# A change to a kernel

A Trainium2 kernel in raw Bass. Each change is traced through the code before it is run; then its result is given, and at the end why.

## The inputs

From the reference program:

~~~python
kernel_name = 'mk_vit_tower_d2_tok_img256_r4_281842'
~~~

The reference program's inputs, by name, type and shape:

~~~text
x: float32 [16, 64, 128, 64]
L0_tok_W: float32 [64, 1152]
L0_attn_qkv_w: float32 [192, 64]
L0_attn_qkv_b: float32 [192]
L0_attn_proj_w: float32 [64, 64]
L0_attn_proj_b: float32 [64]
L0_attn_bias_table: float32 [104]
L0_ffn_route_id: int32 [64]
L0_ffn_Wi: float32 [128, 64]
L0_ffn_bi: float32 [128]
L0_ffn_Wr: float32 [2, 16, 128, 128]
L0_ffn_br: float32 [2, 16, 128]
L0_ffn_Ws: float32 [2, 1, 128, 128]
L0_ffn_bs: float32 [2, 1, 128]
L0_ffn_Wo: float32 [64, 128]
L0_ffn_bo: float32 [64]
L1_attn_qkv_w: float32 [192, 64]
L1_attn_proj_w: float32 [64, 64]
L1_attn_proj_b: float32 [64]
L1_ffn_Wg: float32 [64, 8]
L1_ffn_bg: float32 [8]
L1_ffn_W1: float32 [8, 64, 128]
L1_ffn_b1: float32 [8, 128]
L1_ffn_W2: float32 [8, 128, 64]
L1_ffn_b2: float32 [8, 64]
~~~

## The kernel

This version passes the check below. Parts that the changes do not touch are left out, as marked.

~~~python
from contextlib import ExitStack
import concourse.bass as bass
from concourse import mybir
F32 = mybir.dt.float32
BF16 = mybir.dt.bfloat16
I32 = mybir.dt.int32
ALU = mybir.AluOpType
ACT = mybir.ActivationFunctionType
AX = mybir.AxisListType
B, C, T, V_LEN = 16, 64, 128, 64
N_TOK = 1024
P = 128
JT = N_TOK // P
H, HD = 8, 8
HID = 128
E = 8
G = 4
EPS = 1e-5
PARTS = 3
PROD = PARTS * PARTS * HD
WINDOW = 7
K_MAX = 96
K_NAT = 96
K_ALL = K_MAX + PARTS
UNITS = 16
HEAD_GROUPS = [(0, 1, 2, 3, 4, 5, 6, 7)]
ROWS_H = 0
HEADS = 4
SUPER = 32
SUPERS = 4
N_ACC = SUPERS // 2
LEAD = 14
TURN = 23
SIDE_TILES = 4
TILES = 8
ATTN = SUPERS * SUPER
DMA_QK = (PARTS + 1) * PARTS * 16
DMA_MAX = HEADS * 16
N_TILES = 2 * B * ATTN
FAR = 2.0 ** 100
SIDE_BANKS = {
# ... lines 42 to 45 left out
class Lin:
    def __init__(self, k, c):
        self.k, self.c = k, c
    def __add__(self, n):
        return Lin(self.k + n.k, self.c + n.c) if isinstance(n, Lin) else Lin(self.k, self.c + n)
    __radd__ = __add__
    def __sub__(self, n):
        return self + (-n)
    def __mul__(self, n):
        return Lin(self.k * n, self.c * n)
    __rmul__ = __mul__
def side_parts(stages):
    for name, b, *more in stages:
        n = {"RL": 8 * PARTS, "SCR": 1 + PARTS}.get(name, max(len(SIDE_BANKS.get(name, ())), 1))
        for k in range(n):
            yield (name, b, k, k == n - 1, *more)
def buffer_of(a, b):
    if isinstance(b, int):
        if (a, b) == (0, 0):
            return 1
        if (a, b) == (1, B - 1):
            return 0
    return a
def loads_before(a, b):
    if isinstance(b, int):
        if (a, b) == (0, 0):
            return 0
        if (a, b) == (1, B - 1):
            return b
    return b - 1 if a == 0 else b + 1
def tiles_before_free(a, b):
    if a == 0:
        return 0 if isinstance(b, int) and b == 0 else (2 * b - 2) * ATTN
    return 2 * b * ATTN if isinstance(b, int) and b == B - 1 else (2 * b + 1) * ATTN
def side_schedule(r, f1, f2, f3, first=False, last=False):
    at = {n: [] for n in range(2 * ATTN)}
    def put(n, name, b, *more, every=2):
        for k, part in enumerate(side_parts([(name, b, *more)])):
            at[n + every * k].append(part)
    def middle_of(b, n):
        for dn, name, *more in ((0, "CT"), (5, "OTR"), (8, "PROJ", 0), (13, "LN1", "a"),
                                (20, "LN2", "a"), (21, "BO"), (29, "TR", "a"), (33, "H1"), (38, "L0"),
                                (44, "L1"), (49, "WO"), (56, "LN1", "1"), (62, "LN2", "1"),
                                (71, "TR", "1"), (77, "QK", 1), (80, "QV", 1)):
            put(n + dn, name, b, *more)
    def short_middle_of(b, n):
        for dn, name, *more in ((0, "CT"), (4, "OTR"), (6, "PROJ", 0), (8, "LN1", "a"),
                                (12, "LN2", "a"), (12, "BO"), (18, "TR", "a"), (20, "H1"), (22, "L0"),
                                (26, "L1"), (30, "WO"), (32, "LN1", "1"), (36, "LN2", "1"),
                                (42, "TR", "1"), (44, "QK", 1), (46, "QV", 1), (54, "SCR", 1),
                                (54, "VC", 1), (58, "RL", 1)):
            put(n + dn, name, b, *more, every=0 if name in ("SCR", "RL") else 2)
    if first:
        put(0, "ZK", 1)
        short_middle_of(r, 4)
        put(72, "HO0", r + 1)
    else:
        put(2, "SCR", r, 1)
# ... lines 104 to 120 left out
        put(85, "OUT", r - 1)
    if f2:
        put(78, "TOKA", r + 2)
        put(83, "LX", r + 2, 1)
        put(97, "TOKB", r + 2)
        put(102, "TOKC", r + 2)
        put(105, "LN1", r + 2, "0")
        put(114, "LN2", r + 2, "0")
        put(123, "TR", r + 2, "0")
        put(127, "QK", r + 2, 0)
        put(131, "QV", r + 2, 0)
        put(134, "VC", r + 2, 0)
        put(139, "SCR", r + 2, 0)
        put(147, "RL", r + 2, 0, every=1)
        put(232, "HO0", r + 2)
    if f3:
        put(96, "WCL", r + 1)
        put(121, "WCA", r + 1)
        if last:
            put(130, "ZK", 0)
            short_middle_of(r + 1, 135)
        else:
            middle_of(r + 1, 133)
    put(156, "HO1", r)
    for q in range(2 * SUPERS):
        put(SUPER * q + TURN, "TN", q + 1)
    for parts in at.values():
        banks = [bk for x in parts if x[0] in SIDE_BANKS for bk in SIDE_BANKS[x[0]][x[2]]]
        assert len(banks) == len(set(banks)), parts
    return at
def program_phases():
    start = [("TOKA", 0), ("TOKB", 0), ("TOKC", 0), ("LN1", 0, "0"), ("LN2", 0, "0"), ("TR", 0, "0"),
             ("QK", 0, 0), ("QV", 0, 0), ("LX", 1, 0), ("TOKA", 1), ("SCR", 0, 0), ("VC", 0, 0), ("LX", 1, 1),
             ("RL", 0, 0), ("HO0", 0), ("TOKB", 1), ("TOKC", 1), ("LN1", 1, "0"), ("LN2", 1, "0")]
    first = {n: [] for n in range(ATTN)}
    for n, *stages in ((2, ("TR", 1, "0")), (5, ("QK", 1, 0)), (9, ("QV", 1, 0)),
                       (13, ("VC", 1, 0)), (14, ("SCR", 1, 0)), (26, ("RL", 1, 0)), (56, ("WCL", 0)),
                       (80, ("WCA", 0))):
        for k, part in enumerate(side_parts(stages)):
            first[n + (1 if part[0] == "RL" else 2) * k].append(part)
    first[-1] = list(side_parts([("TN", 0)]))
    for q in range(SUPERS):
        first[SUPER * q + TURN] += side_parts([("TN", q + 1)])
    ending = side_schedule(B - 1, True, False, False)
    last = {n: [] for n in range(ATTN)}
    end = []
    for n in sorted(ending):
        for x in ending[n]:
            if x[0] in ("SCR", "VC", "RL") or x[0] == "TN" and n >= TURN + SUPER * (SUPERS - 1):
                continue
            if n < ATTN:
                last[n].append(x)
            else:
                end.append(x)
    f1 = side_schedule(B, True, False, False)
    end += [x for n in sorted(f1) for x in f1[n] if x[0] not in ("SCR", "VC", "RL", "HO1", "TN")]
    return [
        ("serial", None, 0, list(side_parts(start))),
        ("first", None, 0, first),
        ("pair", 0, ATTN, side_schedule(0, False, True, True, first=True)),
        ("pair", 1, 3 * ATTN, side_schedule(1, True, True, True)),
        *(("pair", r, ATTN + 2 * ATTN * r, side_schedule(r, True, True, True)) for r in range(2, B - 2)),
        ("pair", B - 2, ATTN + 2 * ATTN * (B - 2), side_schedule(B - 2, True, False, True, last=True)),
        ("last", None, ATTN * (2 * B - 1), last),
        ("serial", None, 0, end),
    ]
LOOP_FROM, LOOP_TO = 2, B - 2
def side_counts(side, before):
    found, now = {}, dict(before)
    steps = side if isinstance(side, dict) else {0: side}
    for s in sorted(steps):
        for n, (name, _, k, is_last, *_) in enumerate(steps[s]):
            found[s, n] = dict(now)
            if is_last:
                now[name] = now.get(name, 0) + 1
            if name in SIDE_BANKS:
                for bk in SIDE_BANKS[name][k]:
                    now[f"bank{bk}"] = now.get(f"bank{bk}", 0) + 1
    return found, now
NAMES = ["LX", "TOKA", "TOKB", "TOKC", "LN1", "LN2", "TR", "QK", "QV", "SCR", "VC", "RL", "HO0", "HO1",
# ... lines 201 to 205 left out
        side = phase[3]
# ... lines 207 to 218 left out
    def take(bank, use):
        prev, last[bank] = last[bank], use
        order.remove(bank)
        order.append(bank)
        return bank, prev
    for kind, _, n0, side in program_phases():
# ... lines 225 to 232 left out
                    bank, prev = take(max(order, key=lambda k: held[k] > tile), ("side", len(side_at)))
# ... lines 234 to 241 left out
TILE_BANK, TILE_PREV, SIDE_AT, SIDE_PREV = score_ring()
# ... lines 243 to 255 left out
def before_phase(kind, it):
    if kind == "first":
        return None
    if kind == "last":
        return 1, B - 2
    return (0, 0) if isinstance(it, int) and it == 0 else (1, it - 1)
def tower_kernel(nc, x, w_dft, dft, const, onehot, qk_w, v_w, pw, qk_scale, wi, routed, shared, wo, bo,
                 table, route, wg, w1, b2, w2, out):
    with ExitStack() as ctx:
        def sb(name, shape, dt=F32):
            return ctx.enter_context(nc.sbuf_tensor(name, shape, dt))
        def bank(name):
            return ctx.enter_context(nc.psum_tensor(name, [P, 512], F32))
        def sem(name):
            return ctx.enter_context(nc.semaphore(name))
        QA = [sb(f"q_rows{a}", [K_ALL, H, N_TOK], BF16) for a in (0, 1)]
        KA = [sb(f"k_rows{a}", [K_ALL, H, N_TOK], BF16) for a in (0, 1)]
        VZ = [sb(f"v_padded{a}", [P, JT, H, 32]) for a in (0, 1)]
# ... lines 274 to 286 left out
        XT = sb("ln_rows", [P, 512])
        Vn = sb("v_natural", [P, JT, 64])
        rec = sb("reciprocals", [P, 2, 4, H])
        OT = sb("attn_or_mask_rows", [P, 512])
        MTf = OT
        WC = sb("group_weights", [P, G, 2, HID + 1])
        WS = sb("shared_weights", [P, 2, HID + 1])
        HE = sb("hidden", [P, E, N_TOK])
        AB, QF = HE[:, 4, :], HE[:, 5, :]
        PT = HE[:, 6:8, :].rearrange("p e n -> p (e n)").bitcast(BF16)[:, 0:PARTS * N_TOK]\
# ... lines 297 to 303 left out
        CT = sb("const", [P, P + 200])
# ... lines 305 to 311 left out
        WQK = [sb(f"w_qk{a}", [P, P]) for a in (0, 1)]
        WV = [sb(f"w_v{a}", [P, 64]) for a in (0, 1)]
        WP = [sb(f"w_proj{a}", [P, 64]) for a in (0, 1)]
# ... lines 315 to 321 left out
        MS = sb("mask_far", [P, E, HID], BF16)
        WI = sb("w_in", [P, HID])
        WO = sb("w_out", [P, 64])
        bob = sb("b_out", [P, 64])
        WG = sb("w_gate", [P, E])
# ... lines 327 to 332 left out
        scr = [nc.dram_tensor(f"q_scratch{a}", (PARTS, 64, N_TOK), BF16, kind="Internal").ap()
               for a in (0, 1)]
        scr_k = [nc.dram_tensor(f"k_scratch{a}", (H, PARTS, HD, N_TOK), BF16, kind="Internal").ap()
                 for a in (0, 1)]
        NAT = [bank("nat0"), bank("nat1"), bank("nat2")]
        four = ctx.enter_context(nc.psum_tensor("side_st", [P, 2048], F32))
        side_pair, score_pair = four[:, 0:1024], four[:, 1024:2048]
        RING = [four[:, 512 * k:512 * k + 512] for k in (1, 2, 3)]
        ACC = bank("acc")
        SIDE = [four[:, 0:512], RING[0]]
        s_dft = sem("dft_in")
        s_rows = [sem("onehot_rows0"), sem("onehot_rows1")]
        s_rest, s_late = sem("late_weights"), sem("late_shared")
        s_dma, s_dve, s_pool, s_pe, s_act = (sem(n) for n in
                                             ("set_dma", "set_dve", "set_pool", "set_pe", "set_act"))
        nat_ready, nat_free, negm_ready = sem("nat_ready"), sem("nat_free"), sem("negm_ready")
        mchain, parts_ready, keys_clear = sem("mchain"), sem("parts_ready"), sem("keys_clear")
        maxrow_in = [sem("maxrow_in0"), sem("maxrow_in1")]
        st_ready, exp_done, pv_done = sem("st_ready"), sem("exp_done"), sem("pv_done")
# ... lines 352 to 361 left out
        bo_done, hid_ready, wc_in, wc_ready = sem("bo_done"), sem("hid_ready"), sem("wc_in"), sem("wc_ready")
# ... lines 363 to 367 left out
        PHASES = counted_phases()
        block = ctx.enter_context(nc.Block())
        def counter(reg):
            def at(n):
                if isinstance(n, Lin):
                    if n.k:
                        assert n.k * LOOP_FROM + n.c > 0 and n.k > 0, (n.k, n.c)
                        return reg[0] * n.k + n.c
                    n = n.c
                return max(n, 0)
            return at
        def run_phases(eng, reg, body):
            for kind, it, n0, side, found in PHASES:
                if kind == "loop":
                    with eng.Fori(LOOP_FROM, LOOP_TO) as r:
                        reg[0] = r
                        body("pair", it, n0, side, found)
                else:
                    body(kind, it, n0, side, found)
        def over(n, d):
            return Lin(n.k // d, n.c // d) if isinstance(n, Lin) else n // d
        def n_tiles(kind):
            return 2 * ATTN if kind == "pair" else ATTN
        def vc_index(a, b):
            if a == 1:
                return 2 * b + 3 if isinstance(b, Lin) or b < B - 1 else 2 * b + 2
            return 2 * b if isinstance(b, Lin) or b > 0 else 1
        HALVES = (slice(0, 64), slice(64, P))
        ON = sq
        N_SET = {}
# ... lines 398 to 402 left out
        SET_DVE, SET_POOL, SET_PE, SET_ACT = 13, 8, 2, 0
        SET_WF, SET_BIAS, LATE = 3, 9, 8
        @block.sync
        def _(eng):
            reg = [None]
            at = counter(reg)
            def alone(_):
                eng.sem_inc(sp_passed, 1)
            def load(dst, src, done=s_dma):
                eng.dma_start(dst, src).then_inc(done, 16)
                N_SET[done] = N_SET.get(done, 0) + 16
            def load_x(b, half):
                item = x[b if isinstance(b, int) else reg[0] * b.k + b.c]
                for hh in range(2):
                    eng.dma_start((x_first if (b, half) == (0, 1) else xt)[64 * hh:64 * hh + 64, :, :],
                                  item.rearrange("c (m h j) v -> c m h (j v)", h=2, j=4)
                                  [:, 8 * half:8 * half + 8, hh]).then_inc(x_in, 16)
                if half == 0:
                    for hh in range(2):
                        eng.dma_start(xe[64 * hh:64 * hh + 64, :], item[:, T - 1, :]).then_inc(edge_in, 16)
# ... lines 423 to 455 left out
            def onehot_rows(a):
                for i in range(PARTS):
                    row = PROD + WINDOW * i
                    load(QA[a][row:row + WINDOW, :, :],
                         hot[0:WINDOW, :].unsqueeze(1).to_broadcast([WINDOW, H, N_TOK]), s_rows[a])
                    load(KA[a][row:row + WINDOW, :, :],
                         bias_parts[:, i, :].unsqueeze(1).to_broadcast([WINDOW, H, N_TOK]), s_rows[a])
            def late_loads():
                for half in twice:
                    load(B2[half.start + E:half.start + 2 * E, :], b2[0:E], s_rest)
                    for a in (0, 1):
                        for c in range(HEADS):
                            for g in range(2):
                                row, head = half.start + HD * (2 * c + g), HD * (HEADS * g + c)
                                load(WP[a][row:row + HD, :], pw[a, head:head + HD], s_rest)
                for e in range(E):
                    load(b1[:, e:e + 1], w1[64, e].unsqueeze(1), s_rest)
                load(routes[:, :], route.unsqueeze(0), s_rest)
            eng.wait_ge(s_dve, SET_BIAS)
            eng.wait_ge(s_pool, SET_POOL)
            onehot_rows(1)
            def max_dma(kind, it, q, n):
                a, b, g, half = super_of(kind, it, q)
                alone(eng.wait_ge(side_free[1], n["bank1"] + 1))
                for hh in range(HEADS):
                    eng.dma_start(QA[buffer_of(a, b)][K_MAX:K_ALL, HEADS * g + hh, half * 512:half * 512 + 512],
                                  mrow[4 * PARTS * hh:4 * PARTS * hh + 4 * PARTS, q % 2, :])\
                        .then_inc(maxrow_in[q % 2], 16)
            def side_stage(stage, n, tile=0):
                name, b, k, _, *more = stage
                if name in ("RL", "SCR") and tile:
                    alone(eng.wait_ge(st_ready, tile))
                if name == "LX":
                    half = more[0]
                    alone(eng.wait_ge(x_used, at(2 * b + half)))
                    load_x(b, half)
                elif name == "SCR":
                    u = buffer_of(more[0], b)
                    if k == 0:
                        alone(eng.wait_ge(split_p, at(4 * (n["SCR"] + 1))))
                        for g in range(2):
                            alone(eng.wait_ge(qk_in[u][g], at(DMA_QK * loads_before(more[0], b))))
                        eng.dma_start(scr[u].rearrange("i p n -> p i n"), PT[0:64, :, :]).then_inc(scr_out, 16)
                    else:
                        eng.dma_start(scr_k[u][:, k - 1], PT[64:P, k - 1, :]).then_inc(scr_out, 16)
                elif name == "RL":
                    a = more[0]
                    u = buffer_of(a, b)
                    if k == 0:
                        alone(eng.wait_ge(scr_out, at(16 * (1 + PARTS) * (n["RL"] + 1))))
                        alone(eng.wait_ge(st_ready, at(tiles_before_free(a, b))))
                        if a == 1 and b in (0, B - 1):
                            alone(eng.wait_ge(keys_clear, 1 if b == 0 else 2))
                    i, j = k // (PARTS + 1) % PARTS, k % (PARTS + 1)
                    g = k // (PARTS * (PARTS + 1))
                    heads = slice(HEADS * g, HEADS * g + HEADS)
                    if j < PARTS:
                        row = PARTS * HD * i + HD * j
                        eng.dma_start(QA[u][row:row + HD, heads, :],
                                      scr[u][i, 0:64, :].rearrange("(h d) n -> d h n", d=HD)[:, heads, :])\
                            .then_inc(qk_in[u][g], 16)
                    else:
                        eng.dma_start(KA[u][PARTS * HD * i:PARTS * HD * (i + 1), heads, :],
                                      scr_k[u][heads].rearrange("h j d n -> (j d) h n")).then_inc(qk_in[u][g], 16)
                elif name == "WCL":
                    if b == 0:
                        eng.wait_ge(s_rest, N_SET[s_rest])
                    alone(eng.wait_ge(hid_ready, at(6 * b)))
                    for g in range(G):
                        idx = b * G + g if isinstance(b, int) else reg[0] * (b.k * G) + (b.c * G + g)
                        e = eng.value_load(routes[0:1, bass.ds(idx, 1)], min_val=0, max_val=15)
                        eng.dma_start(WC[:, g, :, :], routed[bass.ds(e, 1)].squeeze(0)).then_inc(wc_in, 16)
                elif name == "OUT":
                    item = b if isinstance(b, int) else reg[0] * b.k + b.c
                    alone(eng.wait_ge(out_ready, at(b + 1)))
                    eng.dma_start(out[item].rearrange("(p j) d -> p j d", j=JT), ot[:, :, :])\
                        .then_inc(out_dma, 16)
            def body(kind, it, n0, side, found):
# ... lines 534 to 540 left out
                for n in sorted(side):
                    for k, stage in enumerate(side[n]):
                        if stage[0] == "TN":
                            max_dma(kind, it, stage[1], found[n, k])
                        else:
                            side_stage(stage, found[n, k],
                                       n0 + n if kind == "first" or kind == "pair" and 0 < it < B - 2 else 0)
            run_phases(eng, reg, body)
            alone(eng.wait_ge(out_dma, at(16 * B)))
        @block.tensor
        def _(eng):
            reg = [None]
            at = counter(reg)
            eng.wait_ge(s_dft, 48)
            for part, w in enumerate((w_low, HE[0:18, 0:2, :])):
# ... lines 556 to 560 left out
                mm.then_inc(s_pe, 1)
            eng.wait_ge(s_dma, N_SET[s_dma])
            for a in range(2):
                mm = eng.matmul(NAT[a][0:WINDOW, :], T3[:, :], prob[0:WINDOW, a, :], start=True, stop=True)
                mm.then_inc(s_pe, 1)
            eng.wait_ge(s_dve, SET_WF)
            def bank_wait(prev):
                if prev is not None:
                    by, value = prev
                    if by == "tile":
                        eng.wait_ge(exp_done, value + 1)
                    elif by == "side":
                        eng.wait_ge(side_free[1], value + 1)
                    else:
                        eng.wait_ge(he_ready, value)
            def side_bank(n, k, use=0, passed=None):
                eng.wait_ge(side_free[k], at(n[f"bank{k}"] + use))
                if passed is not None:
                    eng.sem_inc(passed, 1)
                if k == 0:
                    return SIDE[0]
                bank_wait(SIDE_PREV[n["bank1"] + use])
                return RING[SIDE_AT[n["bank1"] + use]]
            def natural(n, rows, w, cols):
                both = side_bank(n, 0), side_bank(n, 1)
                for j in range(4):
                    for par, half in enumerate(HALVES):
                        mm = eng.matmul(both[par][:, j * cols:j * cols + cols], rows[half, j * P:j * P + P],
                                        w[half, :], start=(j == 0), stop=True, skip_group_check=True)
                        if j == 3:
                            mm.then_inc(side_full[par], 1)
            def tok_block(n, dst, cols, rhs):
                for j in range(4):
                    mm = eng.matmul(dst[:, 0:cols], Wf[:, j, :, :].rearrange("p a o -> p (a o)"), rhs(j),
                                    start=(j == 0), stop=(j == 3))
                return mm
            def side_stage(stage, n, tile, slot):
                name, b, k, is_last, *more = stage
                if name in ("TOKA", "TOKB"):
# ... lines 600 to 716 left out
                elif name == "OUT":
# ... lines 718 to 722 left out
                    mm.then_inc(side_full[0], 1)
            def turn(n0, q, n):
                eng.wait_ge(parts_ready, over(n0, SUPER) + q + 1)
                eng.matmul(side_bank(n, 1)[:, 0:P], mpart[:, q % 2, :], ident_b[:, :], start=True, stop=True)\
                    .then_inc(side_full[1], 1)
            def nat(kind, it, n0, m):
                q, j = m // SUPER, m % SUPER
                a, b, g, half = super_of(kind, it, q)
                u = buffer_of(a, b)
                if q % SUPERS == 0 and j == 0:
                    if a == 0 and b < 2:
                        eng.wait_ge(s_rows[u], 2 * PARTS * 16)
                    eng.wait_ge(qk_in[u][0], at(DMA_QK * (loads_before(a, b) + 1)))
                if q % SUPERS == 1 and j == 0:
                    eng.wait_ge(qk_in[u][1], at(DMA_QK * (loads_before(a, b) + 1)))
                use = n0 + m
                eng.wait_ge(nat_free, at(use - len(NAT) + 1))
                h, c, kh = HEADS * g + j // 8, half * 512 + j % 8 // 2 * P, j % 2
                eng.matmul(NAT[use % len(NAT)][:, :], QA[u][0:K_NAT, h, c:c + P],
                           KA[u][0:K_NAT, h, kh * 512:kh * 512 + 512], start=True, stop=True)\
                    .then_inc(nat_ready, 1)
            def scores(kind, it, n0, n):
                q, i = n // SUPER, n % SUPER
                a, b, g, half = super_of(kind, it, q)
                u = buffer_of(a, b)
                if i == 0:
                    eng.wait_ge(maxrow_in[q % 2], at(DMA_MAX * (over(n0, 2 * SUPER) + q // 2 + 1)))
                bank_wait(TILE_PREV[n0 + n])
                t, h = i // HEADS, HEADS * g + i % HEADS
                eng.matmul(RING[TILE_BANK[n0 + n]][:, :], KA[u][0:K_ALL, h, t * P:t * P + P],
                           QA[u][0:K_ALL, h, half * 512:half * 512 + 512], start=True, stop=True)\
                    .then_inc(st_ready, 1)
            def pv(a, b, g, n0, first_tile):
                t = first_tile % SUPER // HEADS
# ... lines 757 to 767 left out
                mm.then_inc(pv_done, 1)
            def body(kind, it, n0, side, found):
                if kind == "serial":
                    for k, stage in enumerate(side):
                        side_stage(stage, found[0, k], N_TILES, 0)
                    return
                if kind == "first":
                    eng.wait_ge(s_dve, SET_DVE)
                    eng.wait_ge(s_pool, SET_POOL)
                    for m in range(SUPER + LEAD):
                        if m == SUPER + LEAD - SUPER + TURN:
                            turn(n0, 0, found[-1, 0])
                        nat(kind, it, n0, m)
                for n in range(n_tiles(kind)):
                    if kind == "first" and n == LATE:
                        eng.wait_ge(s_rest, N_SET[s_rest])
                    for k, stage in enumerate(side[n]):
                        if stage[0] == "TN":
                            turn(n0, stage[1], found[n, k])
                        else:
                            side_stage(stage, found[n, k], n0 + n, n)
                    ahead = n + SUPER + LEAD
                    q = ahead // SUPER
                    two_banks = TILE_PREV[n0 + n] == ("tile", n0 + n - 2)
                    scores_first = n % HEADS >= 2 or not two_banks
                    if scores_first:
                        scores(kind, it, n0, n)
                    if kind != "last" or q < SUPERS:
# ... lines 796 to 809 left out
        def _(eng):
            reg = [None]
            at = counter(reg)
            eng.wait_ge(s_dma, N_SET[s_dma])
            def full(n, k, use=0):
                eng.wait_ge(side_full[k], at(n[f"bank{k}"] + use + 1))
                return SIDE[0] if k == 0 else RING[SIDE_AT[n["bank1"] + use]]
            by_patch = AB[:, :].rearrange("p (j v n) -> p j v n", j=JT, n=2)
            def by_parity(tile, par):
                return tile.rearrange("p (j a q) -> p a j q", j=4, a=2)[:, par]
            def half_patches(bk, half):
                v = bk[:, :].rearrange("p (m v) -> p m v", m=8)
                eng.activation(by_patch[0:64, :, :, half], v[0:64], ACT.Copy)
                if half == 1:
                    eng.activation(by_patch[64:P, JT - 1, :, 0], v[64:P, 0, :], ACT.Copy)
                return eng.activation(by_patch[64:P, 0:JT - 1, :, half], v[64:P, 1:8, :], ACT.Copy)
            def side_stage(stage, n):
                name, b, k, is_last, *more = stage
                if name == "TOKA" and k == 0:
# ... lines 829 to 845 left out
                elif name == "TR":
                    eng.wait_ge(xt_used, at(n["TR"]))
                    bk = full(n, 0)
                    eng.activation(XT[:, :], bk[:, :], ACT.Copy).then_inc(side_free[0], 1)
                    eng.wait_ge(side_free[0], at(n["bank0"] + 1))
                    eng.sem_inc(xt_ready, 1)
                elif name == "QK":
                    eng.wait_ge(split_p, at(4 * n["QK"]))
                    eng.wait_ge(y_ready, at(n["FY8"]))
                    if n["QK"] == 0:
                        eng.wait_ge(s_dve, SET_DVE)
                    for par in range(2):
                        bk = full(n, par)
# ... lines 859 to 879 left out
                elif name in ("L0", "L1"):
                    ll = int(name[1])
                    if ll == 0:
                        eng.wait_ge(wc_ready, at(b + 1))
                    bk = full(n, k)
                    for g in (2 * k, 2 * k + 1):
# ... lines 886 to 901 left out
            def hidden(b, n):
                eng.wait_ge(h1n_ready, at(n["WO"]))
                eng.wait_ge(y_ready, at(b))
                eng.wait_ge(h0n_ready, at(n["TOKC"]))
                eng.wait_ge(scr_out, at(16 * (1 + PARTS) * n["QK"]))
                for e in range(E):
                    both = side_pair if e % 2 == 0 else score_pair
                    eng.wait_ge(fw_ready, at(E * b + e + 1))
                    eng.activation(HE[:, e, :], both[:, :], ACT.Gelu, bias=b1[:, e:e + 1]).then_inc(he_ready, 1)
                eng.wait_ge(he_ready, at(E * (b + 1)))
                eng.sem_inc(xt_used, 1)
            def acc_out(half, n0, q):
                if q % SUPERS == 1:
                    eng.wait_ge(tail_d, at(2 * (over(n0, ATTN) + q // SUPERS)))
                eng.wait_ge(pv_done, at(over(n0 + SUPER * (q + 1), HEADS)))
                eng.activation(acc_sb[:, half * 512:half * 512 + 512], ACC[:, :], ACT.Copy)\
                    .then_inc(acc_free, 1)
            def body(kind, it, n0, side, found):
                if kind == "serial":
                    for k, stage in enumerate(side):
                        if stage[0] == "FW":
                            hidden(stage[1], found[0, k])
                        side_stage(stage, found[0, k])
                    return
                for n in range(n_tiles(kind)):
                    if kind == "first" and n == LATE:
                        eng.wait_ge(s_rest, N_SET[s_rest])
                    for k, stage in enumerate(side[n]):
                        if stage[0] == "FW":
                            hidden(stage[1], found[n, k])
                    eng.wait_ge(st_ready, at(n0 + n + 1))
                    if n % HEADS == 0:
                        eng.wait_ge(pv_done, at(over(n0 + n - HEADS, HEADS)))
                    eng.activation(prob[:, n % TILES, :], RING[TILE_BANK[n0 + n]][:, :], ACT.Exp).then_inc(exp_done, 1)
# ... lines 936 to 947 left out
        def _(eng):
# ... lines 949 to 951 left out
            def step(ins):
                ins.then_inc(s_dve, 1)
                done[0] += 1
                eng.wait_ge(s_dve, done[0])
            for tile in (QA[0], KA[0]):
                ins = eng.memset(tile[64:K_ALL, :, :], 0.0)
# ... lines 958 to 967 left out
            step(ins)
            eng.wait_ge(s_dma, N_SET[s_dma])
            step(eng.tensor_copy(hot, prob[0:2 * WINDOW, 0:2, :].rearrange("p a c -> p (a c)")))
            eng.wait_ge(s_pe, 4)
# ... lines 972 to 983 left out
            step(ins)
            eng.wait_ge(s_pool, 1)
            for half in HALVES:
                for e in range(E):
# ... lines 988 to 994 left out
            def full(n, k, use=0):
                eng.wait_ge(side_full[k], at(n[f"bank{k}"] + use + 1))
                return SIDE[0] if k == 0 else RING[SIDE_AT[n["bank1"] + use]]
            def nat3(bk):
                return bk[:, :].rearrange("p (j c) -> p j c", j=JT)
            def nat4(bk, cols):
                return bk[:, 0:4 * cols].rearrange("p (j c) -> p j c", j=4)
            def passed_both(n):
                for par in range(2):
                    eng.wait_ge(side_free[par], at(n[f"bank{par}"] + 1))
            def side_stage(stage, n):
                name, b, k, is_last, *more = stage
                if name == "ZK":
                    eng.wait_ge(st_ready, ATTN if b == 1 else ATTN * (2 * B - 2))
                    eng.memset(KA[b][64:K_MAX, :, :], 0.0).then_inc(keys_clear, 1)
                elif name == "TOKC":
                    eng.wait_ge(ho0, at(b))
                    bk = full(n, 0)
                    eng.tensor_copy(h0n[:, :, :], nat3(bk)).then_inc(side_free[0], 1)
                    eng.wait_ge(side_free[0], at(n["bank0"] + 1))
                    eng.sem_inc(h0n_ready, 1)
                elif name == "LN1":
# ... lines 1017 to 1026 left out
                elif name == "LN2":
                    eng.wait_ge(ln_p, at(6 * n["LN2"] + 3))
                    eng.tensor_reduce(ln_s[:, 2, :], sq[:, :, :], AX.X, ALU.add).then_inc(ln_d, 1)
                elif name == "QV":
                    eng.wait_ge(vc_done, at(n["QV"]))
                    for par in range(2):
                        bk = full(n, par)
# ... lines 1034 to 1052 left out
                elif name == "PROJ":
                    h, turn = (h0c, ho0) if more[0] == 0 else (h1c, ho1)
                    eng.wait_ge(turn, at(b + 1))
                    for par in range(2):
                        bk = full(n, par)
# ... lines 1058 to 1068 left out
                elif name == "GATE":
                    eng.wait_ge(xt_ready, at(n["TR"]))
                    for par in range(2):
                        bk = full(n, par)
# ... lines 1073 to 1096 left out
                elif name == "OUT":
# ... lines 1098 to 1101 left out
                    eng.sem_inc(out_ready, 1)
            def rows_out(n0, q, n):
                v = over(n0, SUPER) + q
                eng.wait_ge(maxrow_in[q % 2], at(DMA_MAX * (v // 2)))
                bk = full(n, 1)
                eng.tensor_copy(mrow[:, q % 2, :], bk[0:PARTS * 4 * HEADS, 0:P]).then_inc(side_free[1], 1)
            def reduce_tile(n0, m):
                q, j, use = m // SUPER, m % SUPER, n0 + m
                eng.wait_ge(nat_ready, use + 1)
                if j == 0:
                    eng.wait_ge(negm_ready, at(over(n0, SUPER) + q - 1))
                eng.tensor_reduce(mx[:, q % 2, j // 8, j % 8 // 2, j % 2:j % 2 + 1], NAT[use % len(NAT)][:, :],
                                  AX.X, ALU.max).then_inc(nat_free, 1)
            def super_max(n0, q):
                v = over(n0, SUPER) + q
                eng.wait_ge(nat_free, at(SUPER * (v + 1)))
                eng.wait_ge(parts_ready, at(v - 1))
                eng.tensor_reduce(neg_max[:, q % 2, :, :], mx[:, q % 2, :, :, :], AX.X, ALU.max, negate=True)\
                    .then_inc(negm_ready, 1)
            def body(kind, it, n0, side, found):
                if kind == "serial":
                    for k, stage in enumerate(side):
                        side_stage(stage, found[0, k])
                    return
                if kind == "first":
                    for m in range(SUPER + LEAD):
                        if m == SUPER + LEAD - SUPER + TURN:
                            rows_out(n0, 0, found[-1, 0])
                        reduce_tile(n0, m)
                        if m % SUPER == SUPER - 1:
                            super_max(n0, m // SUPER)
                for n in range(n_tiles(kind)):
                    if kind == "first" and n == LATE:
                        eng.wait_ge(s_rest, N_SET[s_rest])
                        for ll in range(2):
                            ins = eng.tensor_tensor(WS[:, ll, 0:HID], WS[:, ll, 0:HID], ident, ALU.add)
                        ins.then_inc(s_late, 1)
                    ahead = n + SUPER + LEAD
                    q = ahead // SUPER
                    if kind != "last" or q < SUPERS:
                        reduce_tile(n0, ahead)
                        if ahead % SUPER == SUPER - 1:
                            super_max(n0, q)
                    for k, stage in enumerate(side[n]):
                        if stage[0] == "TN":
                            rows_out(n0, stage[1], found[n, k])
                        else:
                            side_stage(stage, found[n, k])
            run_phases(eng, reg, body)
        @block.gpsimd
        def _(eng):
            reg = [None]
            at = counter(reg)
            def alone(_):
                eng.sem_inc(pool_passed, 1)
            n_set = [0]
            def clear(ap, value=0.0):
                eng.memset(ap, value).then_inc(s_pool, 1)
                n_set[0] += 1
                eng.wait_ge(s_pool, n_set[0])
            clear(MS[:, :, :])
            clear(QA[1][64:K_ALL, :, :])
# ... lines 1164 to 1168 left out
            for a in (0, 1):
                for g in range(2):
                    ins = eng.memset(VZ[a][:, :, HEADS * g:HEADS * g + HEADS, 16 * g + HD:16 * g + HD + 1], 1.0)
            ins.then_inc(s_pool, 1)
            eng.wait_ge(s_pool, SET_POOL)
            eng.wait_ge(s_dma, N_SET[s_dma])
            def wide(col):
                return ln_s[:, col, :].unsqueeze(2).to_broadcast([P, JT, 64])
            def side_stage(stage, n):
                name, b, _, is_last, *more = stage
                if not is_last:
                    return
                if name == "LN1":
                    src = {"0": h0n, "a": h0c, "1": h1n, "m": h1c}[more[0]]
                    k6 = 6 * n["LN1"]
                    alone(eng.wait_ge(ln_d, at(2 * n["LN1"] + 1)))
                    alone(eng.wait_ge(xt_ready, at(n["LN1"])))
                    alone(eng.wait_ge(gate_d, at(6 * n["RANK"])))
                    eng.tensor_scalar(ln_s[:, 1, :], ln_s[:, 0, :], 1.0 / 64, 0.0, ALU.mult, ALU.add)\
# ... lines 1188 to 1192 left out
                elif name == "LN2":
                    k6 = 6 * n["LN2"]
                    alone(eng.wait_ge(ln_d, at(2 * n["LN2"] + 2)))
                    eng.tensor_scalar(ln_s[:, 3, :], ln_s[:, 2, :], 1.0 / 64, EPS, ALU.mult, ALU.add)\
                        .then_inc(ln_p, 1)
# ... lines 1198 to 1213 left out
                elif name == "VC":
                    a = more[0]
                    alone(eng.wait_ge(vn_ready, at(n["VC"] + 1)))
                    alone(eng.wait_ge(pv_done, at(over(tiles_before_free(a, b), HEADS))))
                    for g in range(2):
# ... lines 1219 to 1238 left out
                elif name == "WCA":
# ... lines 1240 to 1242 left out
                    for g in range(G):
                        ins = eng.tensor_tensor(WC[:, g, :, :], WC[:, g, :, :], WS[:, :, :], ALU.add)
                    ins.then_inc(wc_ready, 1)
                elif name == "GATE":
                    for m, (tile, tri) in enumerate(((xc, low), (sq, upp))):
# ... lines 1248 to 1252 left out
                    eng.tensor_tensor(xc[:, :, :], xc[:, :, :], sq[:, :, :], ALU.add).then_inc(gate_p, 1)
            def split_max(n0, q):
                v = over(n0, SUPER) + q
                alone(eng.wait_ge(negm_ready, at(v + 1)))
                alone(eng.wait_ge(maxrow_in[q % 2], at(DMA_MAX * (v // 2))))
                p, nm, rs = mparts[q % 2], neg_max[:, q % 2, :, :], mres[:, q % 2, :, :]
                eng.tensor_scalar(p[:, :, 0, :], nm, 1.0, 0.0, ALU.mult, ALU.add).then_inc(mchain, 1)
                alone(eng.wait_ge(mchain, at(3 * v + 1)))
                eng.tensor_tensor(rs, nm, p[:, :, 0, :], ALU.subtract).then_inc(mchain, 1)
                alone(eng.wait_ge(mchain, at(3 * v + 2)))
                eng.tensor_scalar(p[:, :, 1, :], rs, 1.0, 0.0, ALU.mult, ALU.add).then_inc(mchain, 1)
                alone(eng.wait_ge(mchain, at(3 * v + 3)))
                eng.tensor_tensor(p[:, :, 2, :], rs, p[:, :, 1, :], ALU.subtract).then_inc(parts_ready, 1)
            def body(kind, it, n0, side, found):
                if kind == "serial":
                    for k, stage in enumerate(side):
                        side_stage(stage, found[0, k])
                    return
                if kind == "first":
                    split_max(n0, 0)
                for n in range(n_tiles(kind)):
                    if kind == "first" and n == LATE:
                        eng.wait_ge(s_rest, N_SET[s_rest])
                    ahead = n + SUPER + LEAD
                    q = ahead // SUPER
                    if ahead % SUPER == SUPER - 1 and (kind != "last" or q < SUPERS):
                        split_max(n0, q)
# ... lines 1280 to 1282 left out
def kernel(**inputs):
# ... lines 1284 to 1289 left out
    def rows(*parts, n=P):
        m = np.concatenate([np.asarray(p, f).reshape(-1, p.shape[-1]) for p in parts])
        return np.concatenate([m, np.zeros((n - m.shape[0], m.shape[1]), f)])
# ... lines 1293 to 1313 left out
    arrays["const"] = np.concatenate(
        [eye, *comb, np.tile(low, (P, 1)), np.tile(upp, (P, 1)), eye[:, 0:64] + eye[:, 64:128],
# ... lines 1316 to 1339 left out
    aps = {k: nc.dram_tensor(f"in_{k}", v.shape, _mybir.dt.from_np(v.dtype), kind="ExternalInput").ap()
           for k, v in arrays.items()}
    result = nc.dram_tensor("out_h", (B, N_TOK, 64), F32, kind="ExternalOutput").ap()
# ... lines 1343 to 1346 left out
~~~

## The check

Each version is built for the chip and then run in the instruction-level simulator with its race detector on. The run must end, and the outputs must be finite and agree with the reference within bounds. A version can fail by a data race, a semaphore race, a deadlock, NaN or inf, wrong values, a read of memory that it has not written, or a refusal by the build. The simulator fills memory that was never written with NaN and refuses most reads of bytes that still belong to an earlier tile.

## Change 1, to the kernel above

~~~diff
--- before.py
+++ after.py
@@ -85,16 +85,16 @@
     def middle_of(b, n):
         for dn, name, *more in ((0, "CT"), (5, "OTR"), (8, "PROJ", 0), (13, "LN1", "a"),
                                 (20, "LN2", "a"), (21, "BO"), (29, "TR", "a"), (33, "H1"), (38, "L0"),
-                                (44, "L1"), (49, "WO"), (56, "LN1", "1"), (62, "LN2", "1"),
-                                (71, "TR", "1"), (77, "QK", 1), (80, "QV", 1)):
+                                (44, "L1"), (50, "WO"), (56, "LN1", "1"), (62, "LN2", "1"),
+                                (71, "TR", "1"), (77, "QK", 1), (83, "QV", 1)):
             put(n + dn, name, b, *more)
     def short_middle_of(b, n):
         for dn, name, *more in ((0, "CT"), (4, "OTR"), (6, "PROJ", 0), (8, "LN1", "a"),
                                 (12, "LN2", "a"), (12, "BO"), (18, "TR", "a"), (20, "H1"), (22, "L0"),
                                 (26, "L1"), (30, "WO"), (32, "LN1", "1"), (36, "LN2", "1"),
-                                (42, "TR", "1"), (44, "QK", 1), (46, "QV", 1), (54, "SCR", 1),
-                                (54, "VC", 1), (58, "RL", 1)):
-            put(n + dn, name, b, *more, every=0 if name in ("SCR", "RL") else 2)
+                                (43, "TR", "1"), (46, "QK", 1), (49, "QV", 1), (55, "SCR", 1),
+                                (55, "VC", 1), (58, "RL", 1)):
+            put(n + dn, name, b, *more, every={"SCR": 0, "RL": 1}.get(name, 2))
     if first:
         put(0, "ZK", 1)
         short_middle_of(r, 4)
@@ -124,12 +124,12 @@
         put(83, "LX", r + 2, 1)
         put(97, "TOKB", r + 2)
         put(102, "TOKC", r + 2)
-        put(105, "LN1", r + 2, "0")
-        put(114, "LN2", r + 2, "0")
-        put(123, "TR", r + 2, "0")
-        put(127, "QK", r + 2, 0)
-        put(131, "QV", r + 2, 0)
-        put(134, "VC", r + 2, 0)
+        put(106, "LN1", r + 2, "0")
+        put(113, "LN2", r + 2, "0")
+        put(122, "TR", r + 2, "0")
+        put(126, "QK", r + 2, 0)
+        put(130, "QV", r + 2, 0)
+        put(133, "VC", r + 2, 0)
         put(139, "SCR", r + 2, 0)
         put(147, "RL", r + 2, 0, every=1)
         put(232, "HO0", r + 2)
@@ -138,9 +138,9 @@
         put(121, "WCA", r + 1)
         if last:
             put(130, "ZK", 0)
-            short_middle_of(r + 1, 135)
+            short_middle_of(r + 1, 132)
         else:
-            middle_of(r + 1, 133)
+            middle_of(r + 1, 134)
     put(156, "HO1", r)
     for q in range(2 * SUPERS):
         put(SUPER * q + TURN, "TN", q + 1)
@@ -151,15 +151,14 @@
 def program_phases():
     start = [("TOKA", 0), ("TOKB", 0), ("TOKC", 0), ("LN1", 0, "0"), ("LN2", 0, "0"), ("TR", 0, "0"),
              ("QK", 0, 0), ("QV", 0, 0), ("LX", 1, 0), ("TOKA", 1), ("SCR", 0, 0), ("VC", 0, 0), ("LX", 1, 1),
-             ("RL", 0, 0), ("HO0", 0), ("TOKB", 1), ("TOKC", 1), ("LN1", 1, "0"), ("LN2", 1, "0")]
-    first = {n: [] for n in range(ATTN)}
-    for n, *stages in ((2, ("TR", 1, "0")), (5, ("QK", 1, 0)), (9, ("QV", 1, 0)),
-                       (13, ("VC", 1, 0)), (14, ("SCR", 1, 0)), (26, ("RL", 1, 0)), (56, ("WCL", 0)),
+             ("RL", 0, 0), ("HO0", 0)]
+    first = {n: [] for n in range(-SUPER - LEAD, ATTN)}
+    for n, *stages in ((-41, ("TOKB", 1)), (-35, ("TOKC", 1)), (-32, ("LN1", 1, "0")), (-24, ("LN2", 1, "0")),
+                       (-14, ("TR", 1, "0")), (-12, ("QK", 1, 0)), (-6, ("QV", 1, 0)), (13, ("VC", 1, 0)), (14, ("SCR", 1, 0)), (26, ("RL", 1, 0)), (56, ("WCL", 0)),
                        (80, ("WCA", 0))):
         for k, part in enumerate(side_parts(stages)):
             first[n + (1 if part[0] == "RL" else 2) * k].append(part)
-    first[-1] = list(side_parts([("TN", 0)]))
-    for q in range(SUPERS):
+    for q in range(-1, SUPERS):
         first[SUPER * q + TURN] += side_parts([("TN", q + 1)])
     ending = side_schedule(B - 1, True, False, False)
     last = {n: [] for n in range(ATTN)}
@@ -544,7 +543,7 @@
                             max_dma(kind, it, stage[1], found[n, k])
                         else:
                             side_stage(stage, found[n, k],
-                                       n0 + n if kind == "first" or kind == "pair" and 0 < it < B - 2 else 0)
+                                       n0 + n if kind in ("first", "pair") else 0)
             run_phases(eng, reg, body)
             alone(eng.wait_ge(out_dma, at(16 * B)))
         @block.tensor
@@ -771,21 +770,22 @@
                     for k, stage in enumerate(side):
                         side_stage(stage, found[0, k], N_TILES, 0)
                     return
-                if kind == "first":
-                    eng.wait_ge(s_dve, SET_DVE)
-                    eng.wait_ge(s_pool, SET_POOL)
-                    for m in range(SUPER + LEAD):
-                        if m == SUPER + LEAD - SUPER + TURN:
-                            turn(n0, 0, found[-1, 0])
-                        nat(kind, it, n0, m)
-                for n in range(n_tiles(kind)):
-                    if kind == "first" and n == LATE:
-                        eng.wait_ge(s_rest, N_SET[s_rest])
+                def side_stages(n):
                     for k, stage in enumerate(side[n]):
                         if stage[0] == "TN":
                             turn(n0, stage[1], found[n, k])
                         else:
                             side_stage(stage, found[n, k], n0 + n, n)
+                if kind == "first":
+                    eng.wait_ge(s_dve, SET_DVE)
+                    eng.wait_ge(s_pool, SET_POOL)
+                    for m in range(SUPER + LEAD):
+                        side_stages(m - SUPER - LEAD)
+                        nat(kind, it, n0, m)
+                for n in range(n_tiles(kind)):
+                    if kind == "first" and n == LATE:
+                        eng.wait_ge(s_rest, N_SET[s_rest])
+                    side_stages(n)
                     ahead = n + SUPER + LEAD
                     q = ahead // SUPER
                     two_banks = TILE_PREV[n0 + n] == ("tile", n0 + n - 2)
@@ -923,9 +923,13 @@
                             hidden(stage[1], found[0, k])
                         side_stage(stage, found[0, k])
                     return
-                for n in range(n_tiles(kind)):
+                for n in sorted(side):
                     if kind == "first" and n == LATE:
                         eng.wait_ge(s_rest, N_SET[s_rest])
+                    if n < 0:
+                        for k, stage in enumerate(side[n]):
+                            side_stage(stage, found[n, k])
+                        continue
                     for k, stage in enumerate(side[n]):
                         if stage[0] == "FW":
                             hidden(stage[1], found[n, k])
@@ -1004,10 +1008,7 @@
                     eng.wait_ge(side_free[par], at(n[f"bank{par}"] + 1))
             def side_stage(stage, n):
                 name, b, k, is_last, *more = stage
-                if name == "ZK":
-                    eng.wait_ge(st_ready, ATTN if b == 1 else ATTN * (2 * B - 2))
-                    eng.memset(KA[b][64:K_MAX, :, :], 0.0).then_inc(keys_clear, 1)
-                elif name == "TOKC":
+                if name == "TOKC":
                     eng.wait_ge(ho0, at(b))
                     bk = full(n, 0)
                     eng.tensor_copy(h0n[:, :, :], nat3(bk)).then_inc(side_free[0], 1)
@@ -1123,10 +1124,15 @@
                     for k, stage in enumerate(side):
                         side_stage(stage, found[0, k])
                     return
+                def side_stages(n):
+                    for k, stage in enumerate(side[n]):
+                        if stage[0] == "TN":
+                            rows_out(n0, stage[1], found[n, k])
+                        else:
+                            side_stage(stage, found[n, k])
                 if kind == "first":
                     for m in range(SUPER + LEAD):
-                        if m == SUPER + LEAD - SUPER + TURN:
-                            rows_out(n0, 0, found[-1, 0])
+                        side_stages(m - SUPER - LEAD)
                         reduce_tile(n0, m)
                         if m % SUPER == SUPER - 1:
                             super_max(n0, m // SUPER)
@@ -1142,11 +1148,7 @@
                         reduce_tile(n0, ahead)
                         if ahead % SUPER == SUPER - 1:
                             super_max(n0, q)
-                    for k, stage in enumerate(side[n]):
-                        if stage[0] == "TN":
-                            rows_out(n0, stage[1], found[n, k])
-                        else:
-                            side_stage(stage, found[n, k])
+                    side_stages(n)
             run_phases(eng, reg, body)
         @block.gpsimd
         def _(eng):
@@ -1178,7 +1180,12 @@
                 name, b, _, is_last, *more = stage
                 if not is_last:
                     return
-                if name == "LN1":
+                if name == "ZK":
+                    alone(eng.wait_ge(st_ready, ATTN if b == 1 else ATTN * (2 * B - 2)))
+                    alone(eng.wait_ge(wc_ready, n["WCA"]))
+                    eng.memset(KA[b][64:K_MAX, :, :], 0.0).then_inc(keys_clear, 1)
+                    alone(eng.wait_ge(keys_clear, 1 if b == 1 else 2))
+                elif name == "LN1":
                     src = {"0": h0n, "a": h0c, "1": h1n, "m": h1c}[more[0]]
                     k6 = 6 * n["LN1"]
                     alone(eng.wait_ge(ln_d, at(2 * n["LN1"] + 1)))
@@ -1268,9 +1275,7 @@
                     for k, stage in enumerate(side):
                         side_stage(stage, found[0, k])
                     return
-                if kind == "first":
-                    split_max(n0, 0)
-                for n in range(n_tiles(kind)):
+                for n in sorted(side):
                     if kind == "first" and n == LATE:
                         eng.wait_ge(s_rest, N_SET[s_rest])
                     ahead = n + SUPER + LEAD
~~~

### Trace

1. Hunks in order.
 - `middle_of`: WO 49→50, QV 80→83. `short_middle_of`: TR/QK/QV/SCR/VC move 1 to 3 slots later, and RL goes from `every=0` to one part per slot.
 - `f2` puts: LN1, LN2, TR, QK, QV, VC shift by 1. Bases: last 135→132, other pairs 133→134.
 - `program_phases`: TOKB, TOKC, LN1, LN2 of item 1 leave the serial start, and `first` gains slots -46..-1. TR, QK, QV of item 1 go negative. TN 0 goes from -1 to -9.
 - Sync: `tile` is now given in every pair (`st_ready`).
 - PE and DVE: `side_stages` runs inside the 46-nat prologue. ACT and Pool loop over `sorted(side)`.
 - ZK (`KA[b][64:K_MAX]`, `keys_clear`) moves from DVE to Pool, with waits on `st_ready`, `wc_ready`, `keys_clear`.
 Deciding lines partly left out: `score_ring`, `counted_phases`, `side_schedule`, `side_stage`, `body`, `super_of`.

2. Constants: ATTN = 4·32 = 128 and LEAD + SUPER = 46. `TILE_BANK[n0 + n]` and `use % len(NAT)` need integers, and `Lin` has neither index nor modulo. The phases reaching those lines therefore carry integer `n0`, so the unwrapped `eng.wait_ge(st_ready, tile)` receives an integer.

3. Prologue lookup: is TN 0 still found? `for q in range(-1, SUPERS)` with `SUPER * q + TURN` gives -9 for q = -1. In PE, m - 46 = -9 gives m = 37; the old test `SUPER + LEAD - SUPER + TURN` is also 37. DVE calls `rows_out(n0, 0, ...)` at the same m. Sync already iterates `sorted(side)`, so `max_dma` is issued there. All three meet the same slot.

4. Who now performs `split_max(n0, 0)` after its explicit call is removed? Pool's loop computes `ahead = n + SUPER + LEAD`; n = -15 gives ahead = 31, so q = 0 and it is called. It waits `negm_ready` ≥ 1, which DVE's `super_max` gives after `reduce_tile` at m = 31. PE's turn at m = 37 waits `parts_ready` ≥ 1. Replaced.

5. Prologue deadlock: PE runs side(m), then nat(m); DVE runs side(m), then reduce(m). `nat` waits `nat_free` ≥ m - 2, which DVE's reduces through m - 3 supply before its side(m). DVE's side(m) can wait for PE's side(m), which follows nat(m - 1); that needs only reduces through m - 4. No cycle there.
 Stage chain: TOKB -41, TOKC -35, LN1 -32, LN2 -24, TR -14. Pool reaches LN2 at -24, before its `negm_ready` wait at -15. DVE's LN2 waits `ln_p` from Pool's LN1, also earlier. ACT for n < 0 runs only `side_stage` and continues, so it has no `st_ready` wait. The order closes.

6. Do the moved stages read anything loaded late? QV of item 1 previously ran at slot 9, after the LATE = 8 wait on `s_rest`; now it runs at -6. The printed `late_loads` writes `B2`, `WP`, `b1`, `routes`. The start phase runs QK 0 and QV 0 of the same layer before any `s_rest` wait, so their layer-0 weights are already needed and present. TOKB/TOKC of item 0 likewise run in the start. No late weight is consumed early.

7. Overwrites: QK 1 at -12 fills the query scratch earlier. ACT first waits `split_p` at 4·1, from the split of QK 0. Pool's own split lines are not printed, but SCR 0 still precedes in the start phase and item 1's own stages keep their relative order. QV on DVE waits `vc_done` ≥ 1, from VC 0. TOKC waits `ho0` ≥ 1, and HO0 of item 0 stays in the start. VC 1 remains at 13 and SCR 1 at 14.

8. ZK on Pool, pair 0, slot 0: waits `st_ready` ≥ 128. All 128 scores of `first` need nats to tile 172, and the supers split by then run to v = 4 (ahead 159, n = 113), already done by Pool. PE gets there without further Pool work.
 `wc_ready` ≥ `n["WCA"]`: `first` holds one WCA at 80, and each WCA does `ins.then_inc(wc_ready, 1)`, so the value 1 is reached.
 For ZK 0 in pair 14: n0 = 128 + 256·14 = 3712, slot 130. The threshold 128·30 = 3840 is the score at slot 127. WCA at 121 precedes, making 16 WCA and 16 increments. Pool's split at n = 113 is past and the next is at 145. No cycle.

9. Is the memset ordered against users of `KA`? PE matmuls complete in program order (the Trainium skill, TensorE), so `st_ready` covers every earlier read of that buffer. RL writes rows 64..71 too. On Sync, RL with a = 1 and k = 0 waits `keys_clear` 1 (b = 0) or 2 (b = 15). PE reads only after `qk_in`. Pool waits on its own `keys_clear` 1, then 2, so counts match. Partitions 64..95 of SBUF are reachable by Pool; no PSUM is touched.

10. RL at one part per slot, pair 0: base 4 + 58 = 62, parts at 62..85. Group 0 is k 0..11, slots 62..73; group 1 is 74..85. Nat for (1,0) starts when n + 46 = 128, n = 82, and waits `qk_in[1][0]`; group 1 is needed at n = 114. Sync's last group-0 wait is `st_ready` ≥ 128 + 73, which PE has passed by slot 82. In pair 14, base 132 gives 190..201 and 202..213, needed at 210 and 242. Both precede their readers.

11. Could the new tile wait block another Sync job? LX half 1 at 83 follows RL at 83, which needs score 82. A PE stage at slot 82 or earlier waiting for that load would hang. In the start, `("TOKA", 1)` precedes `("LX", 1, 1)`, so TOKA does not consume half 1; TOKB does, at 97. TN at 55, 87, 183, 215 feed scores at 64, 96, 192, 224; RL before each waits for at most the same slot. For RL (0,2) at 147: 128 + 147 = 275 exceeds its free threshold of 256. Safe.

12. Slot collisions: `side_schedule` asserts distinct banks per slot. Pair 0: TR 47, QK 50, QV 53, against TN 55. QV's evacuation takes both banks in one `for par in range(2)`, and `natural` covers all columns, so one part fits. Pair 14: TR 175, QK 178, QV 181, TN 183. Ordinary pairs: WO 184 beside TN 183, QK 211 and QV 217 around TN 215. L0 has two parts (172, 174), L1 178, 180. No clash from the printed part counts; `SIDE_BANKS` itself is not visible.

13. PSUM: earlier bank-1 uses are numbered by `side_counts` over `sorted(steps)`, which includes negative slots. `SIDE_AT` comes from partly unseen `score_ring`; the old `first[-1]` shows that a negative slot already had to be accepted. Each use still waits `side_free`, then `bank_wait`.

14. Weighing: no failing line is found. The riskiest new access is Pool's memset of `KA[b][64:K_MAX]`, closed by its `st_ready` wait and RL's `keys_clear` wait. Remaining doubt is the unseen ring and part counts with the new negative slots. The forecast is a pass.

Verdict before the run: it passes the check (chance of passing: 77 in 100).

### Result

The version passed the check. It also gave the right result on a Trainium2 chip.

## Why change 1 passed

A near version failed with a data race:

~~~text
RaceCondition: Serialization hazard (Pool instruction with Q7 core 4 writing SBUF partitions 64-79 then Pool instruction with Q7 core 0 writing SBUF partitions 64-79): the earlier instruction is Pool instruction #1198 and engine Pool is only synchronized with Pool instructions through #1194 when the current instruction issues; two Q7 cores both reading, or both writing, the same 16 SBUF partitions at the same time can corrupt data and hang the Pool engine (seen on trn2 hardware). Make the Pool engine wait for the earlier instruction's completion before it issues the current one.
Earlier instruction:
[cut]
~~~

From that version to this one:

~~~diff
--- before.py
+++ after.py
@@ -1183,4 +1183,5 @@
                 if name == "ZK":
                     alone(eng.wait_ge(st_ready, ATTN if b == 1 else ATTN * (2 * B - 2)))
+                    alone(eng.wait_ge(wc_ready, n["WCA"]))
                     eng.memset(KA[b][64:K_MAX, :, :], 0.0).then_inc(keys_clear, 1)
                     alone(eng.wait_ge(keys_clear, 1 if b == 1 else 2))
~~~

The weakest place is the memset that moved to Pool: `eng.memset(KA[b][64:K_MAX, :, :], 0.0)` starts at partition 64, so Q7 core 0 writes partitions 64-79. A preceding Pool instruction that starts at partition 0 has core 4 on those partitions. The message states the rule: two Q7 cores writing the same 16 partitions at once can corrupt data and hang the engine, and Pool must wait for the earlier completion.

The one line that differs, `alone(eng.wait_ge(wc_ready, n["WCA"]))`, supplies that wait. WCA's loop of `tensor_tensor` into `WC[:, g, :, :]` ends with `ins.then_inc(wc_ready, 1)`. In pair 0 the count is 1, in the last pair 16. The message does not name the earlier instruction in its printed part; the last WCA addition before a ZK is the likely one, since waiting for it cleared the report. In the last pair, `st_ready` counts PE score matmuls and does not stand for the completion of WCA's additions on Pool.

The following side is closed by `alone(eng.wait_ge(keys_clear, 1 if b == 1 else 2))`, which holds Pool until the memset is done. In the unchanged code ZK ran on DVE, so no pair of Q7 cores was involved.

The trace in hindsight. Step 8 showed that the `wc_ready` wait is reachable, and step 9 ordered `KA` against PE and the reloads. Neither saw what `wc_ready` is for: the trace never asked which Q7 core writes partitions 64-79, so the deciding hazard was left open.

Step 9's "RL writes rows 64..71 too" is right: RL's last key row block starts at `PARTS * HD * i` with i = 2 and covers rows 48 to 71. False, step 14: the memset is "closed by its `st_ready` wait and RL's `keys_clear` wait"; it also needs the `wc_ready` wait before it and Pool's own `keys_clear` wait after it.

Steps 12 and 13 rested on the unseen `SIDE_BANKS` and `score_ring`; the pass settles those doubts for the simulator.

To carry over. When a memset at a nonzero start partition moves to Pool, map its Q7 cores from that start and check for a completion wait between it and its Pool neighbours whose operands start elsewhere.
